# A change to a kernel

A Trainium2 kernel in raw Bass. Each change is traced through the code before it is run; then its result is given, and at the end why.

## The inputs

From the reference program:

~~~python
kernel_name = 'mk_adaln_attn_ffn_d1_seqx_r8_677b2c'
~~~

The reference program's inputs, by name, type and shape:

~~~text
x: float32 [32, 32, 512]
itok_B_0_7: int32 [32]
itok_B_2182_4065: int32 [32]
itok_Bx16_0_63: int32 [32, 16]
itok_B_207_1644: int32 [32]
_lenS: int32 [32]
L0_cond_W_sess: float32 [8, 32, 64]
L0_cond_b_sess: float32 [8, 64]
L0_cond_W2: float32 [64, 32]
L0_cond_b2: float32 [32]
L0_attn_w_down: float32 [128, 512]
L0_attn_b_down: float32 [128]
L0_attn_w_up: float32 [512, 128]
L0_attn_b_up: float32 [512]
L0_attn_gate1: float32 []
L0_attn_hy_in_w: float32 [552, 128]
L0_attn_hy_conv_w: float32 [288, 1, 7]
L0_attn_hy_conv_b: float32 [288]
L0_attn_hy_dt_bias: float32 [4]
L0_attn_hy_A_log: float32 [4]
L0_attn_hy_D: float32 [4]
L0_attn_hy_fcD_w: float32 [4, 256]
L0_attn_hy_norm_w: float32 [256]
L0_attn_hy_out_w: float32 [128, 256]
L0_cond2_Wq: float32 [4096, 512]
L0_cond2_Wk: float32 [1024, 512]
L0_cond2_Wv: float32 [1024, 512]
L0_cond2_Wo: float32 [512, 4096]
L0_cond2_q_norm_w: float32 [128]
L0_cond2_k_norm_w: float32 [128]
L0_cond2_k_cache: float32 [64, 32, 8, 128]
L0_cond2_v_cache: float32 [64, 32, 8, 128]
L0_ffn_Wq: float32 [64, 512]
L0_ffn_Wr: float32 [48, 64]
L0_ffn_aux_keys: float32 [128, 64]
L0_ffn_aux_values: float32 [128, 512]
L0_ffn_Wvd: float32 [32, 512]
L0_ffn_Wvu: float32 [512, 32]
L0_ffn_Wu1: float32 [128, 512]
L0_ffn_bu1: float32 [128]
L0_ffn_Wu2: float32 [1, 128]
L0_ffn_bu2: float32 [1]
L0_ffn_gate_w1: float32 []
L0_ffn_gate_bias: float32 []
L0_ffn_log_rel: float32 [128]
~~~

## The kernel

This version passes the check below. Parts that the changes do not touch are left out, as marked.

~~~python
from contextlib import ExitStack
import numpy as np
import concourse.bass as bass
from concourse import mybir
F32 = mybir.dt.float32
F16 = mybir.dt.float16
I32 = mybir.dt.int32
ACT = mybir.ActivationFunctionType
ALU = mybir.AluOpType
AXX = mybir.AxisListType.X
ds = bass.ds
P = 128
B, S, HID = 32, 32, 512
TOK = B * S
HALF = TOK // 2
KC = HID // P
SESS, CHID = 8, 64
DM, DIN, DST, NH, DCONV = 128, 256, 16, 4, 7
PADL = S + DCONV - 1
D, HQ, HK = 128, 32, 8
REP = HQ // HK
PAGES, NPP = 64, 16
LC = NPP * S
LK = LC + S
BOT, RDIM, NSLOT, TOPK, VB = 64, 48, 128, 8, 32
SCALE = 1.0 / float(np.sqrt(D))
THETA = 10000.0
TILES = TOK // P
BPT = P // S
PACK_A = [
# ... lines 31 to 37 left out
PACK_B = [
    ("ident", P), ("iota", LC),
]
PACK_C = [
# ... lines 42 to 45 left out
def columns(pack):
    at, out = 0, {}
    for name, n in pack:
        out[name] = (at, n)
        at += n
    return out, at
COL_A, COLS_A = columns(PACK_A)
COL_B, COLS_B = columns(PACK_B)
COL_C, COLS_C = columns(PACK_C)
PI2_A, PI2_B = 6.28125, 0.0019350051879882812
PI2_C = float(2 * np.pi - PI2_A - PI2_B)
ROUND = 12582912.0
PI = 3.1415925
NEG = -1e30
EPS_HYDRA, EPS_QK = 1e-5, 1e-6
INTS = 4 * B
NPAIR = B // 2
NCHAIN = 44
KTILES, VTILES, QTILES = 16, 16, 16
WCOLS = 512
WTILES = 8
WSCALE = 256.0
QTURNS = 4
WSLOTS = [("wkT", n) for n in range(2)] + [("wvT", n) for n in range(2)] + [("wqT", n) for n in range(HK)]
UNITS = B * HK
def adaln_attention_ffn(nc, t):
    with ExitStack() as ctx:
        def sem(name):
            return ctx.enter_context(nc.semaphore(name))
        def sb(stack, name, shape, dt=F32):
            return stack.enter_context(nc.sbuf_tensor(name, shape, dt))
        psum = ctx.enter_context(nc.psum_tensor("psum", [P, 8, 512], F32))
        def bank(n):
            return psum[:, n, :]
        pkb = sb(ctx, "pkb", [P, COLS_B])
        x2T = sb(ctx, "x2T", [P, KC, TOK])
        ints = sb(ctx, "ints", [P, INTS], I32)
# ... lines 83 to 89 left out
        with ExitStack() as c1:
            wland = sb(c1, "wland", [P, 2, KC, WCOLS])
            w16 = sb(c1, "w16", [P, 2, 2, KC, WCOLS], F16)
            tabs = sb(c1, "tabs", [P, 4, TOK])
            with ExitStack() as s1:
                pka = sb(s1, "pka", [P, COLS_A])
                xmid = sb(s1, "xmid", [P, TOK])
                u = sb(s1, "u", [P, TOK])
                with ExitStack() as st:
                    xc = sb(st, "xc", [2 * S, NPAIR, HID])
                    wgat = sb(st, "wgat", [2 * S, NPAIR, P])
                    wst = sb(st, "wst", [2 * S, 2, P])
                    cmask = sb(st, "cmask", [2 * S, NPAIR])
                    tmask = sb(st, "tmask", [P, KC, B])
                    onehot = sb(st, "onehot", [SESS, B])
                    bias1 = sb(st, "bias1", [P, NPAIR])
                    hbuf = sb(st, "hbuf", [P, 2, HID])
                    condT = sb(st, "condT", [P, KC, TOK])
                    ang = sb(st, "ang", [P, TOK])
                    turns = sb(st, "turns", [P, 2, TOK])
                with ExitStack() as st:
# ... lines 111 to 114 left out
                    Bt = sb(st, "Bt", [DST, TOK])
                    Ct = sb(st, "Ct", [DST, TOK + 2])
                    zs = sb(st, "zs", [P, 2, TOK])
                    xtok = sb(st, "xtok", [P, TILES, DIN])
                    dtv = sb(st, "dtv", [P, 5, TILES * 2 * NH])
                    dtd = sb(st, "dtd", [P, 4, TILES * NH])
                    negA = sb(st, "negA", [P, NH])
                    Rm = sb(st, "Rm", [P, 2, TILES * NH, S])
                    E = sb(st, "E", [P, TILES * NH, S])
                    W12 = sb(st, "W12", [P, 2, TILES, S])
                    M = sb(st, "M", [P, TILES * NH, P])
                    yb = sb(st, "yb", [P, 2, TOK])
                    rb = sb(st, "rb", [P, 2, HALF])
                    outw = sb(st, "outw", [P, 2, DM])
                    alpha = sb(st, "alpha", [P, 3])
            T12 = Rm
            with ExitStack() as st:
                KT = sb(st, "KT", [P, PAGES * HK * S])
                x16 = sb(st, "x16", [P, 2, KC, TOK], F16)
                stage = sb(st, "stage", [P, 4, REP * HALF])
                ab = sb(st, "ab", [P, 3, 2, HALF])
# ... lines 136 to 153 left out
        with ExitStack() as st:
# ... lines 155 to 167 left out
            AV = sb(st, "AV", [NSLOT, VB])
# ... lines 169 to 180 left out
        def A(name, rows=P, lo=0):
            a, n = COL_A[name]
            return pka[lo:lo + rows, a:a + n]
        def G(name, rows=P, lo=0):
            a, n = COL_B[name]
            return pkb[lo:lo + rows, a:a + n]
        def C(name, rows=P, lo=0):
            a, n = COL_C[name]
            return pkc[lo:lo + rows, a:a + n]
        s_pka, s_pkb, s_x, s_ids, s_xT = sem("s_pka"), sem("s_pkb"), sem("s_x"), sem("s_ids"), sem("s_xT")
        s_wz, s_gather = sem("s_wz"), sem("s_gather")
        s_prep, s_bias = sem("s_prep"), sem("s_bias")
        s_masks = sem("s_masks")
        s_wst = sem("s_wst")
        s_h1, s_g1 = sem("s_h1"), sem("s_g1")
        s_co, s_ca, s_cT = sem("s_co"), sem("s_ca"), sem("s_cT")
        s_dn, s_xm = sem("s_dn"), sem("s_xm")
        s_xc = sem("s_xc")
        s_ang, s_sin, s_tab = sem("s_ang"), sem("s_sin"), sem("s_tab")
        s_hz, s_hzs = sem("s_hz"), sem("s_hzs")
        s_u = sem("s_u")
        s_hd = sem("s_hd")
        s_pr, s_xp = sem("s_pr"), sem("s_xp")
        s_dtp, s_nv, s_ey = sem("s_dtp"), sem("s_nv"), sem("s_ey")
# ... lines 205 to 209 left out
        s_al, s_hf, s_up, s_x2 = sem("s_al"), sem("s_hf"), sem("s_up"), sem("s_x2")
        s_w, s_wh, s_wl = [sem("s_w0"), sem("s_w1")], sem("s_wh"), sem("s_wl")
# ... lines 212 to 234 left out
        block = ctx.enter_context(nc.Block())
        def after(eng, sem, value):
            if not isinstance(value, int) or value > 0:
                eng.wait_ge(sem, value)
        def page_number(eng, b, n):
            return eng.value_load(table[0:1, ds(NPP * b + n, 1)], min_val=0, max_val=PAGES - 1)
        def bc(ap, axis, shape):
            return ap.unsqueeze(axis).to_broadcast(shape)
        def score(j):
            return psum[:, 2 * (j % 2):2 * (j % 2) + 2, :].rearrange("p a n -> p (a n)")[:, 0:LK]
        def by_batch(ap):
            return ap.rearrange("p (b s) -> p b s", s=S)
        ko = [stage[:, 2 * h:2 * h + 2, :].rearrange("p a n -> p (a n)").rearrange("p (b g s) -> p b g s", g=HK, s=S)
# ... lines 248 to 250 left out
        ksq = [vo[:, n, :] for n in range(2)]
        diag = [vo[:, 2 + n, :].rearrange("p (a c) -> p a c", c=P) for n in range(2)]
        def landed(par, h):
            return oland[:, par, B // 2 * h:B // 2 * (h + 1)].rearrange("p b (r s) -> p b r s", r=REP)
        def head_major(part, h):
            return part[:, :, HALF * h:HALF * h + HALF].rearrange("p r (b s) -> p b r s", s=S)
        @block.sync
        def _(sp):
            sp.dma_start(ints[:, :], t["ints"]).then_inc(s_ids, 16)
            sp.dma_start(pka[:, :], t["packa"]).then_inc(s_pka, 16)
            xv = t["x"].rearrange("(p j) c w -> (j c) p w", j=2)
            for j in range(2):
                sp.dma_start(xc[S * j:S * j + S, :, :],
                             t["x"].rearrange("(p j) c w -> j c p w", j=2)[j]).then_inc(s_x, 16)
            sp.wait_ge(s_ids, 16)
            sp.wait_ge(s_wz, 1)
            with sp.Fori(0, NPAIR) as p:
                for j in range(2):
                    sid = sp.value_load(ints[0:1, ds(2 * p + j, 1)], min_val=0, max_val=SESS - 1)
                    sp.dma_start(wgat[S * j:S * j + S, ds(p, 1), CHID * j:CHID * j + CHID],
                                 t["wsess"][ds(sid, 1), :, :].rearrange("a c h -> c a h")).then_inc(s_gather, 16)
            sp.dma_start(x2T[:, :, :], t["xT"].rearrange("(k p) n -> p k n", p=P)).then_inc(s_xT, 16)
            sp.dma_start(pkb[:, :], t["packb"]).then_inc(s_pkb, 16)
            sp.dma_start(table[:, :], t["table"]).then_inc(s_ids, 16)
            def load_weights(n):
                if n >= 2:
                    sp.wait_ge(s_wh, n - 1)
                    sp.wait_ge(s_wl, n - 1)
                name, at = WSLOTS[n]
                sp.dma_start(wland[:, n % 2], t[name].rearrange("(k p) n -> p k n", p=P)[:, :, WCOLS * at:WCOLS * at + WCOLS]).then_inc(s_w[n % 2], 16)
            for n in range(3):
                load_weights(n)
# ... lines 283 to 307 left out
            def load_keys(b, par):
                after(sp, s_sc, 8 * b - 8)
                sp.dma_start(qring[:, par, :], t["q_s"][ds(b, 1)].rearrange("a p n -> p (a n)")).then_inc(s_in[par], 16)
                sp.dma_start(kring[:, par, NPP, :], t["k_s"][ds(b, 1)].rearrange("a p n -> p (a n)")).then_inc(s_in[par], 16)
            def load_values(b, par):
                after(sp, s_pv, 8 * b - 8)
                sp.dma_start(vring[0:S, par, BPT, :], t["v_s"][ds(S * b, S), :]).then_inc(s_v[par], 16)
                for n in range(NPP):
                    page = page_number(sp, b, n)
                    sp.dma_start(vring[S * (n % BPT):S * (n % BPT) + S, par, n // BPT, :],
                                 pages[ds(page, 1)].rearrange("a s n -> s (a n)")).then_inc(s_v[par], 16)
            def store(b, par):
                sp.wait_ge(s_ov, 8 * b + 8)
                sp.dma_start(t["o_s"][ds(b, 1)].rearrange("a p n -> p (a n)"), oring[:, par, :]).then_inc(s_ost[par], 16)
# ... lines 322 to 340 left out
            def load_output_weights(g):
                sp.dma_start(wolands[g % 2][:, :, :],
                             t["woT"][REP * D * g:REP * D * (g + 1), :].rearrange("(h p) n -> p h n", p=P)).then_inc(s_wo[g % 2], 16)
            def load_outputs(g, lo, hi, done):
                sp.dma_start(oland[:, g % 2, lo:hi, :], ov[:, lo:hi, P * g:P * g + P]).then_inc(done[g % 2], 16)
# ... lines 346 to 372 left out
        def _(pool):
# ... lines 374 to 389 left out
            pool.memset(Ct[:, TOK + 1:TOK + 2], 0.0).then_inc(s_hz, 1)
            pool.memset(M[:, :, :], 0.0).then_inc(s_hz, 1)
            with pool.Fori(0, 2) as i:
                pool.wait_ge(s_W, 16 * i + 16)
                pool.wait_ge(s_seg, 2 * i + 2)
                w4 = bc(W12[:, 1], 2, [P, TILES, NH, S])
                d4 = bc(dtd[:, 1].rearrange("p (a h) -> p a h", h=NH), 3, [P, TILES, NH, S])
                pool.tensor_tensor(T12[:, 1].rearrange("p (a h) s -> p a h s", h=NH), w4, d4, ALU.mult).then_inc(s_T, 1)
                pool.wait_ge(s_T, 3 * i + 2)
                pool.tensor_tensor(T12[:, 0], T12[:, 0], T12[:, 1], ALU.add).then_inc(s_T, 1)
            pool.wait_ge(s_x2, 2 * KC)
            for n in range(2 * KC):
                h, k = n // KC, n % KC
                sl = slice(HALF * h, HALF * h + HALF)
                pool.wait_ge(s_xh, n + 1)
                pool.tensor_tensor(x16[:, 1, k, sl], x2T[:, k, sl], x16[:, 0, k, sl], ALU.subtract).then_inc(s_xl, 1)
            for n in range(KTILES):
                pool.wait_ge(s_ab, n + 1)
                pool.tensor_tensor(ab[:, n % 3, 0, :], ab[:, n % 3, 0, :], ab[:, n % 3, 1, :], ALU.add).then_inc(s_add, 1)
            with pool.Fori(0, QTURNS) as i:
                for n in range(QTILES):
# ... lines 411 to 414 left out
                    pool.tensor_tensor(qor[m % 2][:, :, r, :], by_batch(ab[:, n % 2, 0, :]),
                                       by_batch(ab[:, n % 2, 1, :]), ALU.add).then_inc(s_po, 1)
            def normalise(n, slot):
                pool.wait_ge(s_rc, n + 1)
                pool.sem_inc(s_seen, 1)
                pool.tensor_scalar(prob[:, slot, :], prob[:, slot, :], ri[:, slot:slot + 1], 1.0,
                                   ALU.mult, ALU.mult).then_inc(s_pn, 1)
            normalise(0, 0)
            normalise(1, 1)
            def pool_turn(i):
                for j in range(16):
                    n = 16 * i + j
                    if not (isinstance(i, int) and n + 2 >= UNITS):
                        normalise(n + 2, (j + 2) % 4)
            pool_turn(0)
            with pool.Fori(1, 15) as i:
                pool_turn(i)
            pool_turn(15)
            pool.wait_ge(s_hT, TILES)
            pool.tensor_tensor(x2T[:, :, :], x2T[:, :, :], hT[:, :, :], ALU.add).then_inc(s_fa, 1)
        @block.scalar
        def _(act):
            with act.Fori(0, 2) as h:
                for p in range(8):
                    n = 8 * h + p
                    if p == 0:
                        act.wait_ge(s_prep, 9)
                    act.wait_ge(s_h1, n + 1)
                    if p >= 2:
                        act.wait_ge(s_co, KC * (n - 1))
                    act.activation(hbuf[:, p % 2, :], bank(p % 2), ACT.Gelu,
                                   bias=bias1[:, ds(n, 1)]).then_inc(s_g1, 1)
                act.wait_ge(s_dn, h + 1)
                act.activation(xmid[:, :].rearrange("p (s b) -> p b s", b=B)[:, ds(16 * h, 16), :],
                               by_batch(bank(6)), ACT.Gelu, bias=A("bdown")).then_inc(s_xm, 1)
            act.wait_ge(s_ang, 2)
            for n in range(2):
                act.activation(turns[:, n, :], turns[:, n, :], ACT.Sin).then_inc(s_sin, 1)
            def split_weights(n, par):
                par %= 2
                act.wait_ge(s_w[par], 8 * n + 16 - 8 * par)
                after(act, s_pj, WTILES * (n - 1))
                act.activation(w16[:, par, 0], wland[:, par], ACT.Copy, scale=WSCALE).then_inc(s_wh, 1)
            split_weights(0, 0)
            act.wait_ge(s_hz, 5)
            act.activation(alpha[:, 0:1], A("gate1"), ACT.Sigmoid).then_inc(s_al, 1)
            act.activation(negA[:, :], A("alog"), ACT.Exp).then_inc(s_al, 1)
            with act.Fori(0, 2) as i:
                for n, (dst, c) in enumerate([(bcpad, None), (xpad, 0), (xpad, 1)]):
                    for h in range(2):
                        act.wait_ge(s_pr, 6 * i + 2 * n + h + 1)
                        src = bank(2 * n + h)[0:3 * DST] if c is None else bank(2 * n + h)
                        out = bcpad[:, 16 * h:16 * h + 16, DCONV - 1:] if c is None else \
                            xpad[:, c, 16 * h:16 * h + 16, DCONV - 1:]
                        act.activation(out, by_batch(src), ACT.Copy).then_inc(s_xp, 1)
                act.wait_ge(s_nv, i + 1)
                act.activation(dtv[:, 2, :], dtv[:, 1, :], ACT.Exp).then_inc(s_ey, 1)
                for n in range(4):
                    act.wait_ge(s_zp, 4 * i + n + 1)
# ... lines 474 to 479 left out
                for h in range(2):
                    act.wait_ge(s_seg, 2 * i + h + 1)
                    act.activation(E[:, 16 * h:16 * h + 16, :], by_batch(bank(h)), ACT.Exp).then_inc(s_E, 1)
                for c in range(2):
                    act.wait_ge(s_cv, 3 * i + c + 2)
# ... lines 485 to 489 left out
                act.wait_ge(s_yz, 4 * i + 4)
                for c in range(2):
                    act.activation(cacc[:, c, :], yb[:, c, :], ACT.Square).then_inc(s_ysq, 1)
                for h in range(2):
                    act.wait_ge(s_rr, 2 * i + h + 1)
                    act.activation(rb[:, h, :], rb[:, h, :], ACT.Sqrt).then_inc(s_rb, 1)
            act.wait_ge(s_x2, 2 * KC)
            for n in range(2 * KC):
                h, k = n // KC, n % KC
                sl = slice(HALF * h, HALF * h + HALF)
                act.activation(x16[:, 0, k, sl], x2T[:, k, sl], ACT.Copy).then_inc(s_xh, 1)
            def key_rms(n):
                act.wait_ge(s_ss, n + 1)
                act.activation(kms[:, n, :], bank(6 + n % 2)[:, 0:4], ACT.Sqrt, bias=eps_qk[:, :]).then_inc(s_kr1, 1)
            for n in range(KTILES):
                act.wait_ge(s_pj, n + 1)
                if n >= 2:
                    act.wait_ge(s_ss, n - 1)
                act.activation(ksq[n % 2], bank(n % 4), ACT.Square, scale=1 / WSCALE).then_inc(s_sq, 1)
                if n % WTILES == 1:
                    split_weights(n // WTILES + 1, n // WTILES + 1)
# ... lines 511 to 515 left out
            for n in range(VTILES):
                act.wait_ge(s_pj, KTILES + n + 1)
                if n >= 4:
                    act.wait_ge(s_vst[n % 4], 16 * (n // 4))
                act.activation(vo[:, n % 4, :], bank(n % 4), ACT.Copy, scale=1 / WSCALE).then_inc(s_ve, 1)
                if n % WTILES == 1:
                    split_weights(3 + n // WTILES, 3 + n // WTILES)
            act.wait_ge(s_kst, 32)
            def act_queries(i):
                for n in range(QTILES):
                    m, r = n // 4, n % 4
                    act.wait_ge(s_pj, KTILES + VTILES + QTILES * i + n + 1)
                    if r == 0:
                        act.wait_ge(s_ss, KTILES + 4 * i + m - 1)
                    act.activation(sqr[m % 2][:, :, r, :], by_batch(bank(n % 4)), ACT.Square, scale=1 / WSCALE).then_inc(s_sq, 1)
                    slot = 4 + 2 * i + n // WTILES
                    if n % WTILES == 1 and not (isinstance(i, int) and slot == len(WSLOTS) - 1):
                        split_weights(slot + 1, n // WTILES + 1)
# ... lines 534 to 538 left out
            def exponentials(n, col, slot):
                act.wait_ge(s_nb, n + 1)
                act.activation(prob[:, slot, :], prob[:, slot, :], ACT.Exp, bias=nb[:, slot:slot + 1],
                               scale=rq[:, col], accum_out=rs[:, slot:slot + 1]).then_inc(s_ex, 1)
# ... lines 543 to 595 left out
            act.wait_ge(s_ler, 1)
            act.activation(sm[:, 1, :], bank(6)[:, 0:TILES], ACT.Sigmoid, bias=C("fbu2")).then_inc(s_sg, 1)
            act.wait_ge(s_ga, 1)
            act.activation(sm[:, 4, :], sm[:, 3, :], ACT.Sigmoid, bias=C("fgb"), scale=C("fgw")).then_inc(s_gb, 1)
            act.wait_ge(s_am, 1)
            for n in range(TILES):
# ... lines 602 to 610 left out
        def _(dve):
            done = [0]
            def prep(ins):
                done[0] += 1
                ins.then_inc(s_prep, 1)
                dve.wait_ge(s_prep, done[0])
            dve.wait_ge(s_ids, 16)
            prep(dve.tensor_copy(intf[:, :], ints[:, :]))
            dve.wait_ge(s_pka, 16)
            dve.tensor_scalar(onehot[:, :], intf[0:SESS, 0:B], A("sessidx", SESS), None, ALU.is_equal).then_inc(s_masks, 1)
            for j in range(2):
                dve.tensor_scalar(cmask[S * j:S * j + S, :], intf[S * j:S * j + S, B + j:2 * B:2],
# ... lines 623 to 627 left out
            dve.wait_ge(s_prep, done[0])
            dve.wait_ge(s_bias, 1)
            for j in range(2):
                dve.tensor_copy(bias1[CHID * j:CHID * j + CHID, :], bank(7)[CHID * j:CHID * j + CHID, j:B:2]).then_inc(s_prep, 1)
            done[0] += 2
            dve.wait_ge(s_prep, done[0])
            dve.wait_ge(s_gather, 16 * B)
            with dve.Fori(0, 2) as h:
                for p in range(8):
                    n = 8 * h + p
                    if p >= 2:
                        dve.wait_ge(s_h1, n - 1)
                    dve.tensor_scalar(wst[:, p % 2, :], wgat[:, ds(n, 1), :].rearrange("p a n -> p (a n)"),
                                      cmask[:, ds(n, 1)], None, ALU.mult).then_inc(s_wst, 1)
                for k in range(KC):
                    dve.wait_ge(s_co, 8 * KC * h + 7 * KC + k + 1)
                    out = condT[:, k, ds(HALF * h, HALF)].rearrange("p (b s) -> p b s", s=S)
                    dve.tensor_tensor(out, by_batch(bank(2 + k)), bc(A("b2"), 1, [P, 16, S]), ALU.add).then_inc(s_ca, 1)
                    dve.wait_ge(s_ca, KC * h + k + 1)
                    dve.tensor_tensor(out, out, bc(tmask[:, k, ds(16 * h, 16)], 2, [P, 16, S]),
                                      ALU.mult).then_inc(s_cT, 1)
            prep(dve.tensor_tensor(by_batch(ang[:, :]), bc(intf[:, 3 * B:4 * B], 2, [P, B, S]),
                                   bc(A("srow"), 1, [P, B, S]), ALU.add))
            prep(dve.tensor_scalar(ang[:, :], ang[:, :], A("invf"), None, ALU.mult))
            for n in range(2):
                tn = turns[:, n, :]
                count = condT[:, n, :]
                if n == 0:
                    dve.wait_ge(s_xc, 2 * KC)
                    dve.wait_ge(s_dn, 2)
                prep(dve.tensor_scalar(count, ang[:, :], float(1 / (2 * np.pi)), 0.25 * n, ALU.mult, ALU.add))
                prep(dve.tensor_scalar(count, count, ROUND, ROUND, ALU.add, ALU.subtract))
                prep(dve.scalar_tensor_tensor(out=tn, in0=count, scalar=-PI2_A, in1=ang[:, :], op0=ALU.mult, op1=ALU.add))
                prep(dve.scalar_tensor_tensor(out=tn, in0=count, scalar=-PI2_B, in1=tn, op0=ALU.mult, op1=ALU.add))
                prep(dve.scalar_tensor_tensor(out=tn, in0=count, scalar=-PI2_C, in1=tn, op0=ALU.mult, op1=ALU.add))
                if n == 1:
                    prep(dve.tensor_scalar(tn, tn, float(np.pi / 2), None, ALU.add))
                dve.tensor_scalar(tn, tn, PI, -PI, ALU.min, ALU.max).then_inc(s_ang, 1)
            for n in range(4):
                sine = n % 2
                dve.wait_ge(s_sin, 2 - sine)
                dve.tensor_scalar(tabs[:, n, :], turns[:, 1 - sine, :], A("qnw") if n < 2 else A("knw"),
                                  A("sign") if sine else 1 / WSCALE, ALU.mult, ALU.mult).then_inc(s_tab, 1)
            def split_weights(n, par):
                par %= 2
                dve.wait_ge(s_wh, n + 1)
                dve.scalar_tensor_tensor(out=w16[:, par, 1], in0=wland[:, par], scalar=WSCALE, in1=w16[:, par, 0],
                                         op0=ALU.mult, op1=ALU.subtract).then_inc(s_wl, 1)
            split_weights(0, 0)
            dve.wait_ge(s_xm, 2)
            dve.wait_ge(s_al, 2)
            prep(dve.tensor_scalar(negA[:, :], negA[:, :], -1.0, None, ALU.mult))
            prep(dve.tensor_scalar(alpha[:, 1:2], alpha[:, 0:1], 1.0, None, ALU.add))
            prep(dve.tensor_scalar(alpha[:, 2:3], alpha[:, 0:1], -1.0, 1.0, ALU.mult, ALU.add))
            for c in range(2):
                prep(dve.tensor_scalar(outw[:, c, :], A("outw")[:, DM * c:DM * c + DM], A("normw")[:, c:c + 1],
                                       None, ALU.mult))
            dve.wait_ge(s_hz, 5)
            dve.tensor_copy(u[:, :], xmid[:, :]).then_inc(s_u, 1)
            ta = "p (a h) -> p a h"
            with dve.Fori(0, 2) as i:
                steps = [0]
                def step(ins):
                    steps[0] += 1
                    ins.then_inc(s_hd, 1)
                    dve.wait_ge(s_hd, NCHAIN * i + steps[0])
# ... lines 694 to 698 left out
                def convolve(src, w, dst):
                    out = dst.rearrange("p (a s) -> p a s", s=S)
                    step(dve.tensor_scalar(out, src[:, :, 0:S], w[:, 0:1], None, ALU.mult))
                    for k in range(1, DCONV):
                        ins = dve.scalar_tensor_tensor(out=out, in0=src[:, :, k:k + S], scalar=w[:, k:k + 1],
                                                       in1=out, op0=ALU.mult, op1=ALU.add)
                        if k < DCONV - 1:
                            step(ins)
                    ins.then_inc(s_cv, 1)
# ... lines 708 to 726 left out
                for d, side in enumerate(("before", "after")):
                    dve.tensor_tensor(Rm[:, d], bc(dtd[:, 2 + d, :], 2, [P, TILES * NH, S]),
                                      bc(A(side), 1, [P, TILES * NH, S]), ALU.mult).then_inc(s_R, 1)
                dve.wait_ge(s_xp, 6 * i + 4)
                convolve(xpad[:, 0], A("convx")[:, 0:DCONV], cacc[:, 0, :])
                for d, side in enumerate(("before", "after")):
                    for m in range(2):
                        dve.wait_ge(s_GG, 4 * i + 2 * d + m + 1)
                        src = bank((6, 4)[d] + m).rearrange("p (a c) -> p a c", a=4)
                        for q in range(BPT):
                            lo = S * q
                            dve.tensor_tensor(W12[lo:lo + S, d, 4 * m:4 * m + 4, :], src[lo:lo + S, :, lo:lo + S],
                                              bc(A(side, S, lo), 1, [S, 4, S]), ALU.mult).then_inc(s_W, 1)
                dve.wait_ge(s_xp, 6 * i + 6)
                convolve(xpad[:, 1], A("convx")[:, DCONV:2 * DCONV], cacc[:, 1, :])
                dve.wait_ge(s_W, 16 * i + 16)
                dve.wait_ge(s_seg, 2 * i + 2)
                dve.tensor_tensor(T12[:, 0].rearrange("p (a h) s -> p a h s", h=NH),
                                  bc(W12[:, 0], 2, [P, TILES, NH, S]),
                                  bc(dtd[:, 0].rearrange(ta, h=NH), 3, [P, TILES, NH, S]), ALU.mult).then_inc(s_T, 1)
                dve.wait_ge(s_T, 3 * i + 3)
                dve.wait_ge(s_E, 2 * i + 2)
                for q in range(BPT):
                    lo = S * q
                    dve.tensor_tensor(M[lo:lo + S, :, lo:lo + S], T12[lo:lo + S, 0], E[lo:lo + S], ALU.mult).then_inc(s_M, 1)
                for n in range(4):
                    c, h = n // 2, n % 2
                    sl = slice(HALF * h, HALF * h + HALF)
                    dve.wait_ge(s_r, 4 * i + n + 1)
# ... lines 756 to 771 left out
                    dve.wait_ge(s_rb, 2 * i + h + 1)
                    ins = dve.tensor_tensor(u[:, sl], bank(6 + h), rb[:, h, :], ALU.mult)
                    if h == 0:
                        step(ins)
                ins.then_inc(s_u, 1)
                assert steps[0] == NCHAIN, steps
            dve.wait_ge(s_u, 3)
            prep(dve.tensor_scalar(u[:, :], u[:, :], alpha[:, 2:3], None, ALU.mult))
            dve.scalar_tensor_tensor(out=u[:, :], in0=xmid[:, :], scalar=alpha[:, 1:2], in1=u[:, :],
                                     op0=ALU.mult, op1=ALU.add).then_inc(s_hf, 1)
            for n in range(2 * KC):
                h, k = n // KC, n % KC
                sl = slice(HALF * h, HALF * h + HALF)
                dve.wait_ge(s_up, n + 1)
                if n == 0:
                    dve.wait_ge(s_xc, 2 * KC)
                dve.scalar_tensor_tensor(out=x2T[:, k, sl], in0=bank(n), scalar=A("bup")[:, k:k + 1],
                                         in1=x2T[:, k, sl], op0=ALU.add, op1=ALU.add).then_inc(s_x2, 1)
            def rotate(tile, slot, h, tab):
                sl = slice(HALF * h, HALF * h + HALF)
                dve.tensor_tensor(ab[:, slot, 0, :], tile, tabs[:, tab, sl], ALU.mult).then_inc(s_ab0, 1)
                dve.tensor_tensor(ab[0:64, slot, 1, :], tile[64:P], tabs[64:P, tab + 1, sl], ALU.mult).then_inc(s_ab0, 1)
                dve.tensor_tensor(ab[64:P, slot, 1, :], tile[0:64], tabs[0:64, tab + 1, sl], ALU.mult).then_inc(s_ab, 1)
            def key_diagonal(n):
                dve.wait_ge(s_kr1, n + 1)
                prep(dve.reciprocal(kms[:, n, :], kms[:, n, :]))
                if n >= 2:
                    dve.wait_ge(s_kb, n - 1)
                dve.tensor_tensor(diag[n % 2], bc(G("ident"), 1, [P, 4, P]), bc(kms[:, n, :], 2, [P, 4, P]),
                                  ALU.mult).then_inc(s_kr2, 1)
            def normalise_key(n):
                h, g = n // 4 % 2, 4 * (n // 8) + n % 4
                dve.wait_ge(s_add, n + 1)
                dve.wait_ge(s_kb, n + 1)
                dve.tensor_tensor(ko[h][:, :, g, :], by_batch(ab[:, n % 3, 0, :]), by_batch(bank(4 + n % 2)),
                                  ALU.mult).then_inc(s_po, 1)
# ... lines 808 to 821 left out
            def copy_page(par, n, page):
                dve.tensor_copy(kring[:, par, n, :], KT[:, ds(page * (HK * S), HK * S)]).then_inc(s_kc, 1)
            def dve_queries(i):
                for n in range(QTILES):
# ... lines 826 to 845 left out
            def cached_mask(b):
                dve.tensor_scalar(mask[:, 0:LC], G("iota"), b, NEG, ALU.is_ge, ALU.mult).then_inc(s_msk, 1)
            def col(tensor, n):
                return tensor[:, n:n + 1] if isinstance(n, int) else tensor[:, ds(n, 1)]
            def masked_max(n, b, j):
                slot = j % 4
                if j % 8 == 0:
                    after(dve, s_mx, n)
                    cached_mask(col(intf, 3 * B + b))
                    dve.wait_ge(s_msk, b + 2)
                dve.wait_ge(s_sc, n + 1)
                after(dve, s_tp, n - 3)
                dve.sem_inc(s_seen, 1)
                dve.tensor_tensor_reduce(out=prob[:, slot, :], in0=score(j), in1=mask[:, :], scale=1.0,
                                         scalar=-3e38, op0=ALU.add, op1=ALU.max,
                                         accum_out=mx[:, slot:slot + 1]).then_inc(s_mx, 1)
            def exponent_bias(n, j):
                slot = j % 4
                dve.wait_ge(s_mx, n + 1)
                dve.tensor_tensor(nb[:, slot:slot + 1], mx[:, slot:slot + 1], col(nrq, n), ALU.mult).then_inc(s_nb, 1)
            def inverse(n, j):
                dve.wait_ge(s_ex, n + 1)
                dve.reciprocal(ri[:, j % 4:j % 4 + 1], rs[:, j % 4:j % 4 + 1]).then_inc(s_rc, 1)
# ... lines 869 to 981 left out
            def encoder_out(n, p):
                pe.wait_ge(s_g1, n + 1)
                for k in range(KC):
                    pe.matmul(bank(2 + k)[:, 2 * S * p:2 * S * p + 2 * S], lhsT=hbuf[:, p % 2, P * k:P * k + P],
                              rhs=A("w2"), start=True, stop=True).then_inc(s_co, 1)
# ... lines 987 to 1083 left out
            def project(out, operands):
                for k in range(KC):
                    for a, b in ((0, 0), (0, 1), (1, 0)):
                        lhsT, rhs = operands(k, a, b)
                        mm = pe.matmul(out, lhsT=lhsT, rhs=rhs, start=(k == 0 and a + b == 0), stop=(k == KC - 1 and a == 1))
                mm.then_inc(s_pj, 1)
            def next_weights(n):
                pe.wait_ge(s_wh, n + 1)
                pe.wait_ge(s_wl, n + 1)
            def key_squares(n):
                pe.wait_ge(s_sq, n + 1)
                if n >= 2:
                    pe.wait_ge(s_kr1, n - 1)
                for c in range(4):
                    mm = pe.matmul(bank(6 + n % 2)[:, c:c + 1], lhsT=ksq[n % 2][:, P * c:P * c + P], rhs=mean_d[:, :],
                                   start=True, stop=True)
                mm.then_inc(s_ss, 1)
            def spread_key_scale(n):
                pe.wait_ge(s_kr2, n + 1)
                if n >= 2:
                    pe.wait_ge(s_po, n - 1)
                pe.matmul(bank(4 + n % 2), lhsT=ones[:, :], rhs=diag[n % 2].rearrange("p a c -> p (a c)"),
                          start=True, stop=True).then_inc(s_kb, 1)
# ... lines 1107 to 1136 left out
            def query_squares(i, m, part):
                h = m % 2
                if part == 0:
                    pe.wait_ge(s_sq, KTILES + QTILES * i + 4 * m + 4)
                for b in range(4 * part, 4 * part + 4):
                    c = 2 * i + (HK * (16 * h + b) + m // 2)
                    mm = pe.matmul(bank(7)[:, c:c + 1] if isinstance(i, int) else bank(7)[:, ds(c, 1)],
                                   lhsT=sqr[h][:, b].rearrange("p r s -> p (r s)"), rhs=mean_d[:, :], start=True, stop=True)
                if part == 3:
                    mm.then_inc(s_ss, 1)
# ... lines 1147 to 1165 left out
            def scores(n, b, j):
                par, g = j // 8 % 2, j % 8
                turn = b // 2 if isinstance(b, int) else None
                if g == 0:
                    pe.wait_ge(s_in[par], 32 * (b // 2) + 32 if isinstance(b, int) else 16 * b + 32 - 16 * par)
                    pe.wait_ge(s_kc, NPP * b + NPP)
                after(pe, s_mx, n - 1)
                q = qring[:, par, P * g:P * g + P]
                s = score(j)
                pe.matmul(s[:, 0:LC].rearrange("p (a c) -> p a c", c=S), lhsT=q,
                          rhs=kring[:, par, 0:NPP, S * g:S * g + S], start=True, stop=True)
                pe.matmul(s[:, LC:LK], lhsT=q, rhs=kring[:, par, NPP, S * g:S * g + S], start=True, stop=True).then_inc(s_sc, 1)
            def transposes(n, j):
                slot = j % 4
                pe.wait_ge(s_pn, n + 1)
                after(pe, s_pt, n - 1)
                after(pe, s_ov, n - 1)
                pe.transpose(bank(6 + j % 2)[0:S, P:2 * P], prob[:, slot, LC:LK], G("ident"))
                for c in range(BPT):
                    mm = pe.transpose(bank(4 + j % 2)[:, P * c:P * c + P], prob[:, slot, P * c:P * c + P], G("ident"))
                mm.then_inc(s_tp, 1)
# ... lines 1187 to 1201 left out
            def pe_turn(i):
                for j in range(16):
                    n = 16 * i + j
                    first = isinstance(i, int) and n == 0
                    transposes(n, j)
                    if not first:
                        jj = (j - 1) % 16
                        weighted(n - 1, 2 * i + jj // 8 if j > 0 else 2 * i - 1, jj)
                    if not (isinstance(i, int) and n + 3 >= UNITS):
                        scores(n + 3, 2 * i + (j + 3) // 8, j + 3)
# ... lines 1212 to 1218 left out
            def turn_tokens(n):
                pe.wait_ge(s_ht, n + 1)
                for k in range(KC):
                    mm = pe.transpose(bank(n)[:, P * k:P * k + P], htok[:, n, P * k:P * k + P], G("ident"))
                mm.then_inc(s_htt, 1)
# ... lines 1224 to 1305 left out
def kernel(x, itok_B_0_7, itok_B_2182_4065, itok_Bx16_0_63, itok_B_207_1644, _lenS, L0_cond_W_sess, L0_cond_b_sess,
# ... lines 1307 to 1315 left out
    def rows(a):
        a = np.asarray(a)
        return a.reshape(-1, P, a.shape[1]).transpose(1, 0, 2).reshape(P, -1)
    def every(a):
        a = np.asarray(a).reshape(1, -1)
        return np.broadcast_to(a, (P, a.shape[1]))
    def pack(cols, total, parts):
        out = np.zeros((P, total), f)
        for name, (at, n) in cols.items():
            a = np.asarray(parts[name])
            assert a.shape[1] == n, (name, a.shape, n)
            out[:a.shape[0], at:at + n] = a
        return out
# ... lines 1329 to 1333 left out
    def spread(a):
        out = np.zeros((3 * DST, a.shape[1]), f)
        out[0:DST], out[2 * DST:] = a[0:DST], a[DST:]
        return out
# ... lines 1338 to 1340 left out
    parts_a = {
# ... lines 1342 to 1345 left out
        "invf": np.tile(1.0 / THETA ** (np.arange(0, D, 2, dtype=f) / D), 2)[:, None],
# ... lines 1347 to 1371 left out
    ints = np.concatenate([np.asarray(a) for a in (itok_B_0_7, _lenS, itok_B_2182_4065, itok_B_207_1644)])
# ... lines 1373 to 1383 left out
    t = {k: nc.dram_tensor(f"in_{k}", v.shape, mybir.dt.from_np(v.dtype), kind="ExternalInput").ap() for k, v in ins.items()}
    for k, shape in (("q_s", (B, D, HQ * S)), ("k_s", (B, D, HK * S)), ("v_s", (TOK, HK * D)), ("o_s", (B, D, HQ * S))):
        t[k] = nc.dram_tensor(k, shape, F32, kind="Internal").ap()
    t["out"] = nc.dram_tensor("out", (HID, TOK), F32, kind="ExternalOutput").ap()
# ... lines 1388 to 1391 left out
~~~

## The check

Each version is built for the chip and then run in the instruction-level simulator with its race detector on. The run must end, and the outputs must be finite and agree with the reference within bounds. A version can fail by a data race, a semaphore race, a deadlock, NaN or inf, wrong values, a read of memory that it has not written, or a refusal by the build. The simulator fills memory that was never written with NaN and refuses most reads of bytes that still belong to an earlier tile.

## Change 1, to the kernel above

~~~diff
--- before.py
+++ after.py
@@ -188,7 +188,7 @@
             a, n = COL_C[name]
             return pkc[lo:lo + rows, a:a + n]
         s_pka, s_pkb, s_x, s_ids, s_xT = sem("s_pka"), sem("s_pkb"), sem("s_x"), sem("s_ids"), sem("s_xT")
-        s_wz, s_gather = sem("s_wz"), sem("s_gather")
+        s_wz, s_gather = sem("s_wz"), [sem(f"s_gather{q}") for q in range(4)]
         s_prep, s_bias = sem("s_prep"), sem("s_bias")
         s_masks = sem("s_masks")
         s_wst = sem("s_wst")
@@ -254,6 +254,11 @@
             return oland[:, par, B // 2 * h:B // 2 * (h + 1)].rearrange("p b (r s) -> p b r s", r=REP)
         def head_major(part, h):
             return part[:, :, HALF * h:HALF * h + HALF].rearrange("p r (b s) -> p b r s", s=S)
+        def gather(eng, j, q):
+            with eng.Fori(4 * q, 4 * q + 4) as p:
+                sid = eng.value_load(ints[0:1, ds(2 * p + j, 1)], min_val=0, max_val=SESS - 1)
+                eng.dma_start(wgat[S * j:S * j + S, ds(p, 1), CHID * j:CHID * j + CHID],
+                              t["wsess"][ds(sid, 1), :, :].rearrange("a c h -> c a h")).then_inc(s_gather[q], 16)
         @block.sync
         def _(sp):
             sp.dma_start(ints[:, :], t["ints"]).then_inc(s_ids, 16)
@@ -264,11 +269,8 @@
                              t["x"].rearrange("(p j) c w -> j c p w", j=2)[j]).then_inc(s_x, 16)
             sp.wait_ge(s_ids, 16)
             sp.wait_ge(s_wz, 1)
-            with sp.Fori(0, NPAIR) as p:
-                for j in range(2):
-                    sid = sp.value_load(ints[0:1, ds(2 * p + j, 1)], min_val=0, max_val=SESS - 1)
-                    sp.dma_start(wgat[S * j:S * j + S, ds(p, 1), CHID * j:CHID * j + CHID],
-                                 t["wsess"][ds(sid, 1), :, :].rearrange("a c h -> c a h")).then_inc(s_gather, 16)
+            for q in range(4):
+                gather(sp, 0, q)
             sp.dma_start(x2T[:, :, :], t["xT"].rearrange("(k p) n -> p k n", p=P)).then_inc(s_xT, 16)
             sp.dma_start(pkb[:, :], t["packb"]).then_inc(s_pkb, 16)
             sp.dma_start(table[:, :], t["table"]).then_inc(s_ids, 16)
@@ -434,6 +436,16 @@
             pool.tensor_tensor(x2T[:, :, :], x2T[:, :, :], hT[:, :, :], ALU.add).then_inc(s_fa, 1)
         @block.scalar
         def _(act):
+            act.wait_ge(s_ids, 16)
+            act.wait_ge(s_wz, 1)
+            for q in range(4):
+                gather(act, 1, q)
+            act.wait_ge(s_pka, 16)
+            act.activation(negA[:, :], A("alog"), ACT.Exp).then_inc(s_al, 1)
+            act.activation(alpha[:, 0:1], A("gate1"), ACT.Sigmoid).then_inc(s_al, 1)
+            act.wait_ge(s_ang, 2)
+            for n in range(2):
+                act.activation(turns[:, n, :], turns[:, n, :], ACT.Sin).then_inc(s_sin, 1)
             with act.Fori(0, 2) as h:
                 for p in range(8):
                     n = 8 * h + p
@@ -447,18 +459,12 @@
                 act.wait_ge(s_dn, h + 1)
                 act.activation(xmid[:, :].rearrange("p (s b) -> p b s", b=B)[:, ds(16 * h, 16), :],
                                by_batch(bank(6)), ACT.Gelu, bias=A("bdown")).then_inc(s_xm, 1)
-            act.wait_ge(s_ang, 2)
-            for n in range(2):
-                act.activation(turns[:, n, :], turns[:, n, :], ACT.Sin).then_inc(s_sin, 1)
             def split_weights(n, par):
                 par %= 2
                 act.wait_ge(s_w[par], 8 * n + 16 - 8 * par)
                 after(act, s_pj, WTILES * (n - 1))
                 act.activation(w16[:, par, 0], wland[:, par], ACT.Copy, scale=WSCALE).then_inc(s_wh, 1)
-            split_weights(0, 0)
-            act.wait_ge(s_hz, 5)
-            act.activation(alpha[:, 0:1], A("gate1"), ACT.Sigmoid).then_inc(s_al, 1)
-            act.activation(negA[:, :], A("alog"), ACT.Exp).then_inc(s_al, 1)
+            act.wait_ge(s_hz, 4)
             with act.Fori(0, 2) as i:
                 for n, (dst, c) in enumerate([(bcpad, None), (xpad, 0), (xpad, 1)]):
                     for h in range(2):
@@ -493,6 +499,7 @@
                 for h in range(2):
                     act.wait_ge(s_rr, 2 * i + h + 1)
                     act.activation(rb[:, h, :], rb[:, h, :], ACT.Sqrt).then_inc(s_rb, 1)
+            split_weights(0, 0)
             act.wait_ge(s_x2, 2 * KC)
             for n in range(2 * KC):
                 h, k = n // KC, n % KC
@@ -631,30 +638,12 @@
                 dve.tensor_copy(bias1[CHID * j:CHID * j + CHID, :], bank(7)[CHID * j:CHID * j + CHID, j:B:2]).then_inc(s_prep, 1)
             done[0] += 2
             dve.wait_ge(s_prep, done[0])
-            dve.wait_ge(s_gather, 16 * B)
-            with dve.Fori(0, 2) as h:
-                for p in range(8):
-                    n = 8 * h + p
-                    if p >= 2:
-                        dve.wait_ge(s_h1, n - 1)
-                    dve.tensor_scalar(wst[:, p % 2, :], wgat[:, ds(n, 1), :].rearrange("p a n -> p (a n)"),
-                                      cmask[:, ds(n, 1)], None, ALU.mult).then_inc(s_wst, 1)
-                for k in range(KC):
-                    dve.wait_ge(s_co, 8 * KC * h + 7 * KC + k + 1)
-                    out = condT[:, k, ds(HALF * h, HALF)].rearrange("p (b s) -> p b s", s=S)
-                    dve.tensor_tensor(out, by_batch(bank(2 + k)), bc(A("b2"), 1, [P, 16, S]), ALU.add).then_inc(s_ca, 1)
-                    dve.wait_ge(s_ca, KC * h + k + 1)
-                    dve.tensor_tensor(out, out, bc(tmask[:, k, ds(16 * h, 16)], 2, [P, 16, S]),
-                                      ALU.mult).then_inc(s_cT, 1)
             prep(dve.tensor_tensor(by_batch(ang[:, :]), bc(intf[:, 3 * B:4 * B], 2, [P, B, S]),
                                    bc(A("srow"), 1, [P, B, S]), ALU.add))
             prep(dve.tensor_scalar(ang[:, :], ang[:, :], A("invf"), None, ALU.mult))
             for n in range(2):
                 tn = turns[:, n, :]
-                count = condT[:, n, :]
-                if n == 0:
-                    dve.wait_ge(s_xc, 2 * KC)
-                    dve.wait_ge(s_dn, 2)
+                count = tabs[:, n, :]
                 prep(dve.tensor_scalar(count, ang[:, :], float(1 / (2 * np.pi)), 0.25 * n, ALU.mult, ALU.add))
                 prep(dve.tensor_scalar(count, count, ROUND, ROUND, ALU.add, ALU.subtract))
                 prep(dve.scalar_tensor_tensor(out=tn, in0=count, scalar=-PI2_A, in1=ang[:, :], op0=ALU.mult, op1=ALU.add))
@@ -663,18 +652,6 @@
                 if n == 1:
                     prep(dve.tensor_scalar(tn, tn, float(np.pi / 2), None, ALU.add))
                 dve.tensor_scalar(tn, tn, PI, -PI, ALU.min, ALU.max).then_inc(s_ang, 1)
-            for n in range(4):
-                sine = n % 2
-                dve.wait_ge(s_sin, 2 - sine)
-                dve.tensor_scalar(tabs[:, n, :], turns[:, 1 - sine, :], A("qnw") if n < 2 else A("knw"),
-                                  A("sign") if sine else 1 / WSCALE, ALU.mult, ALU.mult).then_inc(s_tab, 1)
-            def split_weights(n, par):
-                par %= 2
-                dve.wait_ge(s_wh, n + 1)
-                dve.scalar_tensor_tensor(out=w16[:, par, 1], in0=wland[:, par], scalar=WSCALE, in1=w16[:, par, 0],
-                                         op0=ALU.mult, op1=ALU.subtract).then_inc(s_wl, 1)
-            split_weights(0, 0)
-            dve.wait_ge(s_xm, 2)
             dve.wait_ge(s_al, 2)
             prep(dve.tensor_scalar(negA[:, :], negA[:, :], -1.0, None, ALU.mult))
             prep(dve.tensor_scalar(alpha[:, 1:2], alpha[:, 0:1], 1.0, None, ALU.add))
@@ -682,7 +659,34 @@
             for c in range(2):
                 prep(dve.tensor_scalar(outw[:, c, :], A("outw")[:, DM * c:DM * c + DM], A("normw")[:, c:c + 1],
                                        None, ALU.mult))
-            dve.wait_ge(s_hz, 5)
+            def rope_tables():
+                for n in range(4):
+                    sine = n % 2
+                    dve.wait_ge(s_sin, 2 - sine)
+                    dve.tensor_scalar(tabs[:, n, :], turns[:, 1 - sine, :], A("qnw") if n < 2 else A("knw"),
+                                      A("sign") if sine else 1 / WSCALE, ALU.mult, ALU.mult).then_inc(s_tab, 1)
+            for h in range(2):
+                for p in range(8):
+                    n = 8 * h + p
+                    if p % 4 == 0:
+                        dve.wait_ge(s_gather[n // 4], 16 * 8)
+                    after(dve, s_h1, n - 1)
+                    dve.tensor_scalar(wst[:, p % 2, :], wgat[:, n, :], cmask[:, n:n + 1], None, ALU.mult).then_inc(s_wst, 1)
+                if h == 0:
+                    rope_tables()
+                for k in range(KC):
+                    dve.wait_ge(s_co, 8 * KC * h + 7 * KC + k + 1)
+                    out = condT[:, k, HALF * h:HALF * h + HALF].rearrange("p (b s) -> p b s", s=S)
+                    dve.tensor_tensor(out, by_batch(bank(2 + k)), bc(A("b2"), 1, [P, 16, S]), ALU.add).then_inc(s_ca, 1)
+                    dve.wait_ge(s_ca, KC * h + k + 1)
+                    dve.tensor_tensor(out, out, bc(tmask[:, k, 16 * h:16 * h + 16], 2, [P, 16, S]),
+                                      ALU.mult).then_inc(s_cT, 1)
+            def split_weights(n, par):
+                par %= 2
+                dve.wait_ge(s_wh, n + 1)
+                dve.scalar_tensor_tensor(out=w16[:, par, 1], in0=wland[:, par], scalar=WSCALE, in1=w16[:, par, 0],
+                                         op0=ALU.mult, op1=ALU.subtract).then_inc(s_wl, 1)
+            dve.wait_ge(s_xm, 2)
             dve.tensor_copy(u[:, :], xmid[:, :]).then_inc(s_u, 1)
             ta = "p (a h) -> p a h"
             with dve.Fori(0, 2) as i:
@@ -746,6 +750,7 @@
                                   bc(dtd[:, 0].rearrange(ta, h=NH), 3, [P, TILES, NH, S]), ALU.mult).then_inc(s_T, 1)
                 dve.wait_ge(s_T, 3 * i + 3)
                 dve.wait_ge(s_E, 2 * i + 2)
+                dve.wait_ge(s_hz, 5)
                 for q in range(BPT):
                     lo = S * q
                     dve.tensor_tensor(M[lo:lo + S, :, lo:lo + S], T12[lo:lo + S, 0], E[lo:lo + S], ALU.mult).then_inc(s_M, 1)
@@ -775,6 +780,7 @@
                         step(ins)
                 ins.then_inc(s_u, 1)
                 assert steps[0] == NCHAIN, steps
+            split_weights(0, 0)
             dve.wait_ge(s_u, 3)
             prep(dve.tensor_scalar(u[:, :], u[:, :], alpha[:, 2:3], None, ALU.mult))
             dve.scalar_tensor_tensor(out=u[:, :], in0=xmid[:, :], scalar=alpha[:, 1:2], in1=u[:, :],
~~~

### Trace

1. The diff, hunk by hunk.
 - `s_gather` becomes four semaphores.
 - New helper `gather(eng, j, q)` writes `wgat`. SP issues j=0 and ACT issues j=1.
 - ACT start: `negA`, `alpha[:, 0:1]` and the two Sin calls on `turns` move ahead of the encoder loop.
 - ACT later: the `s_hz` wait falls from 5 to 4, and `split_weights(0, 0)` moves after the 2-trip loop.
 - DVE: the angle chain moves before the encoder and uses `tabs[:, n, :]` as `count`. The waits on `s_xc` 8 and `s_dn` 2 leave that place.
 - DVE: the `negA`, `alpha` and `outw` preparation now precedes the encoder. The encoder loop is unrolled, with `rope_tables()` inside h=0.
 - DVE: the wait on `s_hz` 5 moves before the writes of `M`, and `split_weights(0, 0)` moves after the loop.

2. Gather counts. For q=0, SP issues p=0..3 and ACT issues p=0..3, so 8 DMAs of 16 give 128. DVE waits `16 * 8` at n=0, 4, 8 and 12, on semaphores 0 to 3. The last group, q=3, covers p=12..15. Each wait is the full total, so shared increments from two queues cannot satisfy it early. The Trainium skill's DMA page allows plain DMAs from SP and ACT, and only the full count means landed; 128 is the full count. Destinations are partitions 0..31, columns 0..63 for j=0, and partitions 32..63, columns 64..127 for j=1. They are disjoint.

3. Can ACT's `s_ids` wait of 16 be met by the later table load? SP issues that load after its own `sp.wait_ge(s_ids, 16)`, so the first 16 have all landed by then. `s_wz` 1 is awaited by both queues. This closes.

4. Deadlock at the start. ACT waits `s_pka`, gives `s_al` 2, then waits `s_ang` 2. DVE reaches `s_ang` 2 from `intf`, `A("srow")` and `A("invf")`, past waits on `s_ids`, `s_pka`, `s_bias` and its own `s_prep`, none of them given by ACT. DVE then waits `s_al` 2, the gathers, and `s_sin` 1 or 2 in `rope_tables`. ACT gives both Sin results before entering its encoder loop, so no cycle appears. At h=0 DVE has already issued all eight `wst` writes before the tables; n=7 needs `s_h1` 6, which PE and ACT can reach only with ACT past its Sin calls. ACT waits on nothing from `rope_tables`, so it does get past them.

5. `wst` trips. n=0 and n=1 have no wait, since `after` skips values at or below 0. n=2 waits `s_h1` 1, n=8 waits 7, n=15 waits 14. Slot p%2 equals n%2 as before, and the previous reader of each slot is n-2, which is count n-1. This holds.

6. `tabs` as `count`. Every use is through `prep`, which waits after each instruction. The rope writes into `tabs[:, 0]` and `tabs[:, 1]` come after the last prep read. `tabs` is in `c1`, outside both inner scopes.

7. Weight split. SP's third load waits `s_wh` 1 and `s_wl` 1, now given after the 2-trip loop. `wland[:, 0]` and `w16` remain in `c1`. ACT gives `s_wh` after its last Sqrt, and DVE's `split_weights(0, 0)` then waits 1. DVE's last trip needs `s_rb`, which precedes ACT's split, so this is in order. SP's lines 283 to 307 are left out, but they follow the third load, and nothing printed in the loop needs them.

8. Are `negA` and `alpha` free to be written this early? Both are allocated in the second `st` scope, whose bytes reuse the first `st` scope. First-scope offsets in bytes per partition:
 - `xc` 0..32768, `wgat` to 40960, `wst` to 41984
 - `cmask` to 42048, `tmask` to 42560, `onehot` to 42688, `bias1` to 42752
 - `hbuf` to 46848, `condT` to 63232, `ang` to 67328, `turns` to 75520

9. Second scope. Let X be the size of the tensors on the left-out lines 111 to 114. After X come `Bt` 4096, `Ct` 4104, `zs` 8192, `xtok` 8192, `dtv` 1280 and `dtd` 512, which sum to 26376. So `negA` starts at about X+26376 and takes 16 bytes. Then `Rm` 8192, `E` 4096, `W12` 2048, `M` 16384, `yb` 8192, `rb` 4096 and `outw` 1024 place `outw` at about X+69400 and `alpha` at about X+70424.

10. How large is X? Its indexing implies `bcpad` at 32*38*4 = 4864, `xpad` at 2*4864 = 9728 and `cacc` at 2*1024*4 = 8192 or more, together at least 22784. One more tensor fits the four lines; the convolved B/C rows of 1024 floats would be 4096, giving X = 26880 as an estimate. `outw` then starts at about 96280 and `alpha` at about 97304, both above 75520. Their early writes touch no first-scope tensor.

11. `negA` falls at about 53256, inside `condT` (46848..63232). That is about float 1602 of `condT`, k=1, columns near 578..581. It stays inside `condT` for any addition to those three tensors up to about 14 KiB. Escaping the first scope altogether would take one above 26 KiB.

12. Follow those bytes. ACT writes exp(alog), and DVE negates it with `prep(dve.tensor_scalar(negA[:, :], negA[:, :], -1.0, ...))`. DVE then runs the encoder, and at h=1, k=1 it writes `condT[:, 1, 512:1024]`, first bias-added and then masked. That covers columns 578..581 on all 128 partitions. No later printed line writes `negA`. The loop that needs the decay rates starts afterwards; the reading line is in the left-out part, but `negA` has no other purpose. In the old order these writes came after the encoder and after `s_hz` 5.

13. Does this appear as a race first? The ACT write is ordered before DVE by `s_al` 2. DVE's overwrite is ordered after the prep waits, and the later read is on the same engine after more waits. The bytes are finite and written, so neither a race nor NaN follows from this place. Unless the simulator refuses the read as foreign bytes, the decay rates become conditioning activations or masked zeros.

14. Other reuse: Pool's memset of `M` may overlap `turns`. Its waits are in the left-out lines 374 to 389. If they lean on `s_tab` 4 as a sign that the encoder is finished, that sign now arrives before `condT` is written. The printed lines cannot settle it. The `s_hz` wait of 4 covers all memsets except the last, `M`, and DVE waits 5 before writing `M`.

15. Weighing. The gathers, tables, weight split and wait graph hold. The fault that follows on every schedule, given the likely scope layout, is that `condT` overwrites `negA` between preparation and use. Finite but wrong decay rates should reach the output. A race through Pool's unseen waits ranks second, and a refusal of the read as foreign bytes third. The forecast is wrong values.

Verdict before the run: it gives wrong values (chance of passing: 13 in 100).

### Result

The version failed with a data race.

~~~text
RaceCondition: Single-core race (core 0)
WRITE(dtv) without proper synchronization with prior op READ(condT) which is Pool instruction #13, but this WRITE is only synchronized with Pool instructions through #5.
Prior Instruction I-1610 :  PL TensorTensor out=[dt.float32@x2T_set:R[Pool_tmp_1615][[4096, 128], [1, 512]]] in=[dt.float32@x2T_set:R[Pool_tmp_1615][[4096, 128], [1, 512]], dt.float32@condT_set:R[Pool_tmp_1617][[4096, 128], [1, 512]]] op=AluOpType.add  update:S[s_xc]++1
Current Instruction I-3318 : DVE TensorTensor wait:S[s_dtp]>=R[DVE_tmp_3315] out=[dt.float32@dtv_set:[[320, 128], [1, 64]]] in=[dt.float32@psum_set+3072:[[4096, 128], [1, 64]], dt.float32@pka_set+1371:[[2992, 128], [0, 8], [1, 8]]] op=AluOpType.add  update:S[s_hd]++1
~~~

## Trying a fix

DVE instruction I-3318 writes `dtv` while Pool instruction #13 (I-1610), which reads `condT` and increments `s_xc`, is not ordered before it; DVE is ordered only after Pool's #5. `dtv` reuses `condT` bytes. Change 1 dropped `dve.wait_ge(s_xc, 2 * KC)` with the old angle buffer and moved the `s_hz` wait of 5 down to `M`; `s_xm` carries PE and ACT, not these Pool reads. While `dtv` reuses those bytes, a repair must supply the order that `s_xc` 8 before the loop gives. `negA` starts 512 bytes after `dtv` ends, so it likely lies in `condT` too: the encoder overwrites it. While it lies there, its Exp and negation must follow the encoder. `alpha` and `outw` lie above the first scope and can stay early, behind `s_al` 1.

~~~diff
--- before.py
+++ after.py
@@ -442,5 +442,4 @@
                 gather(act, 1, q)
             act.wait_ge(s_pka, 16)
-            act.activation(negA[:, :], A("alog"), ACT.Exp).then_inc(s_al, 1)
             act.activation(alpha[:, 0:1], A("gate1"), ACT.Sigmoid).then_inc(s_al, 1)
             act.wait_ge(s_ang, 2)
@@ -466,4 +465,5 @@
                 act.activation(w16[:, par, 0], wland[:, par], ACT.Copy, scale=WSCALE).then_inc(s_wh, 1)
             act.wait_ge(s_hz, 4)
+            act.activation(negA[:, :], A("alog"), ACT.Exp).then_inc(s_al, 1)
             with act.Fori(0, 2) as i:
                 for n, (dst, c) in enumerate([(bcpad, None), (xpad, 0), (xpad, 1)]):
@@ -653,6 +653,5 @@
                     prep(dve.tensor_scalar(tn, tn, float(np.pi / 2), None, ALU.add))
                 dve.tensor_scalar(tn, tn, PI, -PI, ALU.min, ALU.max).then_inc(s_ang, 1)
-            dve.wait_ge(s_al, 2)
-            prep(dve.tensor_scalar(negA[:, :], negA[:, :], -1.0, None, ALU.mult))
+            dve.wait_ge(s_al, 1)
             prep(dve.tensor_scalar(alpha[:, 1:2], alpha[:, 0:1], 1.0, None, ALU.add))
             prep(dve.tensor_scalar(alpha[:, 2:3], alpha[:, 0:1], -1.0, 1.0, ALU.mult, ALU.add))
@@ -688,4 +687,7 @@
                                          op0=ALU.mult, op1=ALU.subtract).then_inc(s_wl, 1)
             dve.wait_ge(s_xm, 2)
+            dve.wait_ge(s_xc, 2 * KC)
+            dve.wait_ge(s_al, 2)
+            prep(dve.tensor_scalar(negA[:, :], negA[:, :], -1.0, None, ALU.mult))
             dve.tensor_copy(u[:, :], xmid[:, :]).then_inc(s_u, 1)
             ta = "p (a h) -> p a h"
~~~

`s_xc` 8 orders all of Pool's reads of `condT` before DVE's second-scope writes, and `negA` is made after the last encoder write. ACT's second `s_al` increment follows its first, so the wait for 1 is safe. ACT's late Exp leans on `s_hz` 4, which likely follows Pool's adds, as it did in the old order. The remaining risk is a left-out Pool wait on `s_tab` or a further hidden reuse. A pass is likelier than not. Chance of passing: 79 in 100.

The patched version passed the check.

The pass confirms that the new order removes the race, and no further fault showed; it was not run on a chip. The patch cures it. It gives up the early preparation of `negA` and keeps the rest of the change. The `negA` hunks were not tested alone, and their need rests on a layout with left-out tensors, as does the claim that `alpha` and `outw` "lie above the first scope". `s_al` 2, through `s_hz` 4, may already carry `s_xc` 8.

## Why change 1 failed

A write to a tensor that reuses bytes must be ordered after the last accesses to the old one, here its last reader; the message and the scopes in the code decide this. Before the change, the `s_xc` wait at the angle chain stood ahead of all that DVE writes in the next scope, although it was placed there for `count`. The surviving `s_xc` wait stands before the `x2T` update, after the loop and so too late.

A chip is exposed too: the Trainium skill's architecture overview calls unsynchronised access by independent engines a real hazard. An early write would put wrong values into `x2T`; no chip run shows it.

`negA` likely breaks the same rule the other way round: a value prepared for the next scope must not be made before the last write to the bytes it will hold. Formerly the ACT wait on `s_hz` 5 and the place after the encoder kept it so. No run reached this effect.

The trace in hindsight. Step 1 recorded that the waits on `s_xc` 8 and `s_dn` 2 leave the angle chain, and no later step asked what else they guarded. `s_dn` 2 stays covered by `s_xm` 2, since ACT waits `s_dn` before each `s_xm`; that chain does not show Pool's reads finished. Step 6 checked only the new home of `count`.

The trace's own layout would have shown the gap. With X = 26880, `dtv` starts at about 51464 and `Rm` covers about 53272 to 61464, both inside `condT` (46848 to 63232), and the printed `dve.tensor_tensor(Rm[:, d], ...)` is a DVE write there. Step 14 looked for a race through Pool's memset of `M` instead.

Steps 8 to 10 and step 12 recount to within a few dozen bytes, given the estimated X. Step 11's "above 26 KiB" should be about 26360 bytes, about 25.7 KiB. Step 15 is false where it says that the wait graph holds. It ranked a possible value error over an unchecked removed wait, and so forecast wrong values where the run gave a data race.

To carry over. When a removed wait seems to belong only to a buffer no longer used there, list the later writes, on that engine and on engines ordered through it, to tensors that reuse the same bytes. For each, find another ordering that covers the old buffer's last accesses.
